# A change to a kernel

A Trainium2 kernel in Tile. Each change is traced through the code before it is run; then its result is given, and at the end why.

## The kernel

This version passes the check below. Parts that the changes do not touch are left out, as marked.

~~~python
from contextlib import ExitStack
import numpy as np
import concourse.bacc as bacc
import concourse.bass as bass
import concourse.tile as tile
from concourse import mybir
from concourse._compat import with_exitstack
from concourse.bass_utils import run_bass_kernel_spmd
F32 = mybir.dt.float32
AF = mybir.ActivationFunctionType
ALU = mybir.AluOpType
AX = mybir.AxisListType
PSUM = bass.MemoryType.PSUM
P = 128
B, S, C = 8, 64, 256
NT = B * S
NI = NT // P
H = 16
M, CY = 1601, 128
KT = (M + P - 1) // P
# ... lines 21 to 24 left out
def _rows(w):
    k, n = w.shape
    kc = -(-k // P)
    if kc * P != k:
        w = np.concatenate([w, np.zeros((kc * P - k, n), w.dtype)], 0)
    return np.ascontiguousarray(w.reshape(kc, P, n).transpose(1, 0, 2)).reshape(P, kc * n)
def _heads(w):
    return np.ascontiguousarray(w.transpose(1, 0, 2)).reshape(w.shape[1], -1)
# ... lines 33 to 41 left out
def _v_slots(w, d):
    order = [h for pair in _slot_heads(d) for h in pair]
    return np.ascontiguousarray(w.reshape(*w.shape[:-1], H, d)[..., order, :]).reshape(w.shape)
def _o_slots(w, d):
    pairs = _slot_heads(d)
    per = P // d
    order = [pairs[sh * per + s][hh] for sh in range(len(pairs) // per) for hh in range(2) for s in range(per)]
    return np.ascontiguousarray(w.reshape(H, d, -1)[order]).reshape(w.shape)
def _wk_slots(w, d):
    hpc = P // d
    out = np.zeros((P, H, CY), w.dtype)
    for h in range(H):
        r = (h % hpc) * d
        out[r : r + d, h, :] = w[:, h * d : (h + 1) * d].T
    return out.reshape(P, H * CY)
def _wv_slots(w, d):
    hpc = P // d
    out = np.zeros((CY, H, P), w.dtype)
    for h in range(H):
        r = (h % hpc) * d
        out[:, h, r : r + d] = w[:, h * d : (h + 1) * d]
# ... lines 63 to 68 stand in the diff
    p = np.arange(P)
    parts = {}
    parts["ident"] = np.eye(P)
# ... lines 72 to 77 stand in the diff
    pos = np.arange(S, dtype=np.float32)
    sign = np.where(p % 2 == 0, -1.0, 1.0)[:, None]
    inv = (np.float32(1.0) / np.float32(10000.0) ** (np.arange(0, 16, 2, dtype=np.float32) / np.float32(16))).astype(np.float32)
    ang = (pos[:, None] * inv[None, :]).astype(np.float32).astype(np.float64)
    a0 = ang[:, (p % 16) // 2].T
    a0 = np.concatenate([a0] * 4, 1)
    parts["r0c"], parts["r0s"] = np.cos(a0), np.sin(a0) * sign
    th = (np.float32(1.0) / np.float32(10000.0) ** (np.arange(P, dtype=np.float32) / np.float32(P))).astype(np.float32)
    ang = (pos[:, None] * th[None, :]).astype(np.float32).astype(np.float64)
    a2 = [ang[:, (c * P + p) // 2].T for c in (0, 0, 1, 1)]
    parts["r2c"] = np.concatenate([np.cos(a) for a in a2], 1)
    parts["r2s"] = np.concatenate([np.sin(a) * sign for a in a2], 1)
    at, n = {}, 0
    for k, v in parts.items():
        at[k] = (n, v.shape[1])
        n += v.shape[1]
    return np.ascontiguousarray(np.concatenate([np.asarray(v, np.float32) for v in parts.values()], 1)), at
def _layout(z):
    a = {}
    a["x"] = np.ascontiguousarray(z["x"].reshape(NI, P, C).transpose(1, 0, 2)).reshape(P, NI * C)
    ctx = z["ctx_512"]
    pad = np.concatenate([ctx, np.zeros((B, KT * P - M, CY), ctx.dtype)], 1)
    pad = np.concatenate([pad, np.ones((B, KT * P, 1), ctx.dtype)], 2)
    a["cn"] = np.ascontiguousarray(pad.reshape(B, KT, P, CY + 1).transpose(0, 2, 1, 3)).reshape(B, P, KT * (CY + 1))
    a["ct"] = np.ascontiguousarray(ctx.transpose(0, 2, 1))
    f = "L0_xattn_"
    for s, short in ((f + "a1_", "a1"), (f + "a2_", "a2")):
        a[short + "wq"] = _rows(_heads(z[s + "wq"]))
        if short == "a1":
            a["a1wk"] = _rows(_heads(z[s + "wk"]))
            a["a1wv"] = _rows(_v_slots(_heads(z[s + "wv"]), 32))
        else:
            a["a2wk"] = _wk_slots(_heads(z[s + "wk"]), 32)
            a["a2wv"] = _wv_slots(_heads(z[s + "wv"]), 32)
        a[short + "li1"] = _rows(_o_slots(z[s + "li1_w"], 32) if short == "a1" else z[s + "li1_w"])
        a[short + "li2"] = _rows(z[s + "li2_w"])
        a[short + "li3"] = _rows(z[s + "li3_w"])
    w = z["L0_attn_Wqkv"]
    wq, wk, wv = w[:, :C], w[:, C : 2 * C], w[:, 2 * C :]
    a["b0q"] = np.concatenate([_rows(wq), _rows(_swap(wq))], 1)
    a["b0k"] = np.concatenate([_rows(wk), _rows(_swap(wk))], 1)
    a["b0vo"] = np.concatenate([_rows(_v_slots(wv, 16)), _rows(_o_slots(z["L0_attn_Wo"], 16))], 1)
    f = "L0_ffn_"
    a["f0g"] = _rows(z[f + "Wg"])
    a["f0up"] = np.stack([np.concatenate([_rows(u), _rows(v)], 1) for u, v in zip(z[f + "W1"], z[f + "W2"])])
    a["f0dn"] = np.stack([_rows(u) for u in z[f + "W3"]])
    a["f0s1"], a["f0s2"], a["f0s3"] = _rows(z[f + "Ws1"]), _rows(z[f + "Ws2"]), _rows(z[f + "Ws3"])
    f = "L1_xattn_"
    a["x1q"] = _rows(z[f + "Wq"])
    a["x1kv"] = np.concatenate([_rows(np.ascontiguousarray(z[f + "Wk"].T)), z[f + "Wv"]], 1)
    f = "L1_attn_"
    t = {k: _rows(np.ascontiguousarray(z[f + k].T)) for k in ("Wk", "Wv", "Wr", "Wo")}
    a["r1a"] = np.concatenate([t["Wk"], t["Wv"]], 1)
    a["r1b"] = np.concatenate([t["Wr"], t["Wo"]], 1)
    a["f1g"] = _rows(z["L1_ffn_w_router"])
    a["f1up"] = np.stack([_rows(u) for u in z["L1_ffn_w1"]])
    a["f1dn"] = np.stack([_rows(u) for u in z["L1_ffn_w2"]])
    f = "L2_xattn_"
    a["x2q"] = _rows(z[f + "Wq"])
    a["x2k"] = _wk_slots(z[f + "Wk"], 64)
    a["x2v"] = _wv_slots(z[f + "Wv"], 64)
    a["x2o"] = _rows(z[f + "Wo"])
    f = "L2_attn_"
    wq, wk = (np.ascontiguousarray(z[f + k].T) for k in ("Wq", "Wk"))
    wv, wu = (np.ascontiguousarray(z[f + k].T) for k in ("Wv", "Wu"))
    a["b2q"] = np.concatenate([_rows(wq), _rows(_swap(wq))], 1)
    a["b2k"] = np.concatenate([_rows(wk), _rows(_swap(wk))], 1)
    a["b2vo"] = np.concatenate([_rows(_v_slots(wv, 16)), _rows(_o_slots(wu, 16))], 1)
    f = "L2_ffn_"
    a["f2g"] = _rows(np.ascontiguousarray(z[f + "gate_w"].T))
    a["f2w"] = np.stack([
        np.concatenate([_rows(u), _rows(v), _rows(d)], 1)
        for u, v, d in zip(z[f + "w1"], z[f + "w3"], z[f + "w2"])
    ])
    a["f2s"] = np.concatenate([_rows(z[f + k]) for k in ("sw1", "sw3", "sw2")], 1)
# ... lines 153 to 161 stand in the diff
    a["b3vo"] = np.concatenate([_rows(_v_slots(z[f + "Wv"], 16)), _rows(_o_slots(z[f + "Wd"], 16))], 1)
    f = "L3_ffn_"
    gates = np.concatenate([z[f + "gate_w"], z[f + "shared_gate_w"]], 0)
    a["f3g"] = _rows(np.ascontiguousarray(gates.T))
    a["f3w"] = np.stack([
        np.concatenate([_rows(u), _rows(d)], 1) for u, d in zip(z[f + "w_gate_up"], z[f + "w_down"])
    ])
    for k, s in (("f3s1", "shared_w_gate"), ("f3s2", "shared_w_up"), ("f3s3", "shared_w_down")):
        a[k] = _rows(np.ascontiguousarray(z[f + s].T))
    cols = {}
    for s in ("a1", "a2"):
        for k in ("lnx_g", "lnx_b", "lny_g", "lny_b", "ln3_g", "ln3_b", "li2_b"):
            cols[f"{s}{k}"] = z[f"L0_xattn_{s}_{k}"]
    bq = z["L0_attn_bqkv"]
    cols["b0q"], cols["b0k"] = bq[:C], bq[C : 2 * C]
    cols["b0qs"], cols["b0ks"] = _swap(bq[:C]), _swap(bq[C : 2 * C])
    cols["x1bq"], cols["x1bk"] = z["L1_xattn_bq"], z["L1_xattn_bk"]
    for k in ("time_decay", "time_first", "time_mix_k", "time_mix_v", "time_mix_r"):
        cols[k] = z["L1_attn_" + k]
    cols["f2b1"], cols["f2b3"] = z["L2_ffn_b1"].reshape(-1), z["L2_ffn_b3"].reshape(-1)
# ... lines 182 to 184 left out
    at, n, parts = {}, 0, []
    for k, v in cols.items():
        c = _pcol(v)
        at[k] = (n, c.shape[1])
        n += c.shape[1]
        parts.append(c)
    a["cols"] = np.ascontiguousarray(np.concatenate(parts, 1))
    rows = {
# ... lines 193 to 196 left out
        "f1b": "L1_ffn_bias", "x2o": "L2_xattn_bo", "b2u": "L2_attn_bu", "f2sb2": "L2_ffn_sb2", "b3d": "L3_attn_bd",
    }
    rows = {k: z[v].reshape(C) for k, v in rows.items()}
    rows["b0v"], rows["b3v"] = _v_slots(bq[2 * C :], 16), _v_slots(z["L3_attn_bv"], 16)
    a["rows"] = np.ascontiguousarray(np.stack(list(rows.values())))
    a["const"], cat = _constants()
    return a, at, {k: i for i, k in enumerate(rows)}, cat
@with_exitstack
def perceiver(ctx: ExitStack, tc: tile.TileContext, d, col_at, row_at, const_at, out):
    nc = tc.nc
    keep = ctx.enter_context(tc.tile_pool(name="keep", bufs=1))
    wpool = ctx.enter_context(tc.tile_pool(name="w", bufs=6))
    rpool = ctx.enter_context(tc.tile_pool(name="r", bufs=4))
    nat = ctx.enter_context(tc.tile_pool(name="nat", bufs=3))
    small = ctx.enter_context(tc.tile_pool(name="small", bufs=4))
    tpool = ctx.enter_context(tc.tile_pool(name="t", bufs=2))
    X = keep.tile([P, NI, C], F32, tag="X", name="X")
    nc.sync.dma_start(X.rearrange("p i c -> p (i c)"), d["x"])
    const = keep.tile([P, d["const"].shape[1]], F32, tag="const", name="const")
    nc.sync.dma_start(const, d["const"])
    cols = keep.tile([P, d["cols"].shape[1]], F32, tag="cols", name="cols")
# ... lines 218 to 222 left out
    def K(name):
        n, w = const_at[name]
        return const[:, n : n + w]
    def col(name, c=0):
        n, _ = col_at[name]
        return cols[:, n + c : n + c + 1]
    ident = K("ident")
    def weight(name, e=None):
        src = d[name] if e is None else d[name][e]
        n = src.shape[1]
        assert n <= WSLOT, (name, n)
        t = wpool.tile([P, WSLOT], F32, tag="w", name=f"w_{name}_{e}")
        nc.sync.dma_start(t[:, :n], src)
        return t[:, :n]
    def chunks(w, n):
        return w.rearrange("p (k n) -> p k n", n=n)
# ... lines 239 to 244 left out
    def evac(dst, src):
        turn[0] ^= 1
        if turn[0]:
            nc.scalar.copy(dst, src)
        else:
            nc.vector.tensor_copy(dst, src)
# ... lines 251 to 258 left out
    def normed(src, name="xn"):
        dst = nat.tile([P, NI, C], F32, tag="nat", name=name)
        for i in range(NI):
            normed_tile(dst[:, i, :], src[:, i, :])
        return dst
    def bc_rows(r):
        return r.unsqueeze(1).to_broadcast([P, NI, C])
    def transposed(ps, src, *affines):
        pairs = affines or (None,)
        dsts = [tpool.tile([P, C // P, NT], F32, tag="T", name="T") for _ in pairs]
        for c in range(C // P):
            t = ps.tile([P, 512], F32, tag="ps", name="pst")
            for i in range(NI):
                nc.tensor.transpose(t[:, i * P : (i + 1) * P], src[:, i, c * P : (c + 1) * P], ident)
            for dst, pair in zip(dsts, pairs):
                if pair is None:
                    evac(dst[:, c, :], t)
                else:
                    nc.vector.tensor_scalar(dst[:, c, :], t, col(pair[0], c), col(pair[1], c), ALU.mult, ALU.add)
        return dsts if affines else dsts[0]
    def lin_T(ps, w, src, n, done, size=None):
        kc = src.shape[1]
        for c in range(-(-n // P)):
            m = min(P, n - c * P)
            t = ps.tile([P, 512], F32, tag="ps", name="psl")
            for k in range(kc):
                nc.tensor.matmul(t[:m, :NT], w[:, k, c * P : c * P + m], src[:, k, :], start=k == 0, stop=k == kc - 1)
            done(c, t[:m, :NT])
    def lin_nat(ps, w, srcT, done):
        kc, n = w.shape[1], w.shape[2]
        for i in range(NI):
            t = ps.tile([P, 512], F32, tag="ps", name="psn")
            for k in range(kc):
                nc.tensor.matmul(t[:, :n], srcT[:, k, i * P : (i + 1) * P], w[:, k, :], start=k == 0, stop=k == kc - 1)
            done(i, t[:, :n])
# ... lines 294 to 305 left out
    def self_pools(key):
        return (
            tc.tile_pool(name="ps", bufs=4, space=PSUM), tc.tile_pool(name="psS", bufs=1, space=PSUM),
            tc.tile_pool(name="psO", bufs=1, space=PSUM), tc.tile_pool(name=key, bufs=2),
        )
    def turned_tile(ps, pool, src, *affines):
        t = ps.tile([P, 512], F32, tag="ps", name="pst")
# ... lines 313 to 315 left out
        for n, pair in enumerate(affines or (None,)):
            dst = pool.tile([P, C // P, P], F32, tag=f"xT{n}", name="xT")
# ... lines 318 to 329 left out
    def self_attention(ps, psS, psO, pool, begin, project, wv, wo, dim, done, bv=None, future=False):
# ... lines 331 to 334 left out
        hm = nhp * 2
# ... lines 336 to 345 left out
        def values(i):
            src = st[i]["src"]
            pv = ps.tile([P, 512], F32, tag="ps", name="psv")
            for k in range(src.shape[1]):
                nc.tensor.matmul(pv[:, : H * dim], src[:, k, :], wv[:, k, :], start=k == 0, stop=k == src.shape[1] - 1)
            for b in range(2):
                half = slice(b * S, (b + 1) * S)
                v3 = lambda x: x[half, : H * dim].rearrange("p (j x) -> p j x", x=2 * dim)
                dst = vzs[i % 3][half, :, b, : 2 * dim]
# ... lines 355 to 361 left out
        def score(i):
            qz, kT = st[i]["qz"], st[i]["kT"]
            x = psS.tile([P, 1024], F32, tag="S", name="psS")
            for c in range(nch):
                for hp in range(nhp):
                    for b in range(2):
                        tok = slice(b * S, (b + 1) * S)
                        for g in range(2):
                            rows = slice(g * 64, g * 64 + 64)
                            at = g * 512 + (c * nhp + hp) * P + b * S
                            pair = qz[rows, 2 * c + b, 2 * hp : 2 * hp + 2, :].rearrange("p h s -> p (h s)")
                            nc.tensor.matmul(x[:, at : at + S], pair, kT[rows, c, tok], start=True, stop=True)
            x3 = x.rearrange("p (j s) -> p j s", s=S)
# ... lines 375 to 377 left out
            pr = pool.tile([P, 16, S], F32, tag="pr", name="pr")
# ... lines 379 to 395 left out
            pT = pool.tile([P, 8, P], F32, tag="pT", name="pT")
            for g, eng in ((0, nc.scalar.copy), (1, nc.vector.tensor_copy)):
                t = ps.tile([P, 512], F32, tag="ps", name="psp")
# ... lines 399 to 426 left out
            t = ps.tile([P, 512], F32, tag="ps", name="pso")
# ... lines 428 to 432 left out
            oT = pool.tile([P, nsh * 2, P], F32, tag="oT", name="oT")
# ... lines 434 to 438 left out
        def leave(i):
            oT = st[i]["oT"]
            t = ps.tile([P, 512], F32, tag="ps", name="psn")
            n = nsh * 2
            for k in range(n):
                nc.tensor.matmul(t[:, :C], oT[:, k, :], wo[:, k, :], start=k == 0, stop=k == n - 1)
            done(i, t[:, :C])
            st[i].clear()
        wavefront(begin, enter, score, turn, answer, turn_out, leave)
    def rope_qk(ps, pool, xT, wq, wk, rope, shift=None):
        a = ps.tile([P, 512], F32, tag="ps", name="psq")
        u = ps.tile([P, 512], F32, tag="ps", name="psw")
# ... lines 451 to 464 left out
    def spread(pool, q, hm, nch):
        n = hm.shape[1]
        qz = pool.tile([P, nch * 2, n, S], F32, tag="qz", name="qz")
# ... lines 468 to 475 left out
    HALF = ((0, 7), (7, KT))
    FLASH = {mybir.EngineType.PE, mybir.EngineType.Activation, mybir.EngineType.DVE}
# ... lines 478 to 481 left out
    def load_T(pool, b):
        t = pool.tile([P, M], F32, tag="ct", name="ct")
        nc.sync.dma_start(t, d["ct"][b])
        return t
    def keys(kt):
        return min(P, M - kt * P)
    def flash(ps, psS, psO, pool, tiles):
        units = [(t, n) for t in range(len(tiles)) for n in range(2)]
        st = [dict() for _ in tiles]
        un = [dict() for _ in units]
        later = []
        def scores(u):
            t, n = units[u]
            tl, s = tiles[t], st[t]
            if n == 0:
                s["nm"] = small.tile([P, 4], F32, tag="nm", name="nm", bufs=6)
            nm = s["nm"]
            lo, hi = HALF[n][0] * P, min(M, HALF[n][1] * P)
            x = psS.tile([P, 1024], F32, tag="S", name="psS")
            for at in range(lo, hi, 512):
                to = min(at + 512, hi)
                tl["scores"](at, to, x[:, at - lo : to - lo])
            nc.vector.tensor_reduce(nm[:, n : n + 1], x[:, : hi - lo], AX.X, ALU.max, negate=True)
            if tl.get("shift") is not None:
                nc.vector.tensor_scalar(nm[:, n : n + 1], nm[:, n : n + 1], tl["shift"], tl["shift"], ALU.subtract, ALU.add)
            if n == 1:
                nc.vector.tensor_tensor(nm[:, 2:3], nm[:, 0:1], nm[:, 1:2], ALU.min)
            un[u]["x"] = x
        def weigh(u):
            t, n = units[u]
            nm = st[t]["nm"]
            lo, hi = HALF[n][0] * P, min(M, HALF[n][1] * P)
            pr = pool.tile([P, 7 * P], F32, tag="P", name="P", bufs=3)
            nc.scalar.activation(pr[:, : hi - lo], un[u]["x"][:, : hi - lo], AF.Exp, bias=nm[:, 2 * n : 2 * n + 1])
            if n == 1:
                nc.scalar.activation(nm[:, 3:4], nm[:, 0:1], AF.Exp, bias=nm[:, 2:3], scale=-1.0)
            un[u]["pr"] = pr
        def turned(u):
            t, n = units[u]
            k0, k1 = HALF[n]
            pr = un[u]["pr"]
            pT = pool.tile([P, 7, P], F32, tag="pT", name="pT", bufs=3)
            for g, eng in ((k0, nc.scalar.copy), (k0 + 4, nc.vector.tensor_copy)):
                kts = list(range(g, min(g + 4, k1)))
                x = ps.tile([P, 512], F32, tag="ps", name="psp")
                for j, kt in enumerate(kts):
                    nc.tensor.transpose(x[: keys(kt), j * P : (j + 1) * P], pr[:, (kt - k0) * P : (kt - k0) * P + keys(kt)], ident)
                whole = [kt for kt in kts if keys(kt) == P]
                m = len(whole)
                eng(pT[:, g - k0 : g - k0 + m, :], x[:, : m * P].rearrange("p (j x) -> p j x", x=P))
                if m < len(kts):
                    eng(pT[: keys(kts[-1]), g - k0 + m, :], x[: keys(kts[-1]), m * P : (m + 1) * P])
            un[u]["pT"] = pT
        def summed(u):
            t, n = units[u]
            tl, s = tiles[t], st[t]
            if n == 0:
                s["oa"] = psO.tile([P, 512], F32, tag="oa", name="psav")
            oa = s["oa"]
            tl["av"](oa[:, n * CO : (n + 1) * CO], un[u]["pT"], range(*HALF[n]))
            un[u].clear()
            if n == 0:
                s["u0"] = pool.tile([P, CO], F32, tag="u0", name="u0")
                return
            u0 = s["u0"]
            nc.scalar.activation(u0, oa[:, :CO], AF.Copy, scale=s["nm"][:, 3:4])
            u1 = pool.tile([P, CO + 1], F32, tag="u1", name="u1")
            nc.vector.tensor_tensor(u1[:, :CO], oa[:, CO : 2 * CO], u0, ALU.add)
            nc.vector.reciprocal(u1[:, CO : CO + 1], u1[:, CY : CY + 1])
            more = tl["done"](u1[:, :CY], u1[:, CO : CO + 1])
            if more:
                later.append(more)
        n = len(units)
        with tc.manual_schedule(engines=FLASH):
# ... lines 556 to 558 left out
                    for f in tiles[units[i + 2][0]].get("before", {}).get(units[i + 2][1], ()):
# ... lines 560 to 573 left out
    def flash_pools(key):
        return (
            tc.tile_pool(name="ps", bufs=2, space=PSUM), tc.tile_pool(name="psS", bufs=2, space=PSUM),
            tc.tile_pool(name="psO", bufs=2, space=PSUM), tc.tile_pool(name=key + "f", bufs=2),
        )
    def cross_attention(ps, psS, psO, pool, qT, wk, wv, dim, scale, outT, ln=None):
# ... lines 580 to 583 left out
        cns, cts, qks, oTs, os = {}, {}, {}, {}, {}
        def fetch(b):
            cns[b] = load_nat(pool, b)
            if not ln:
                cts[b] = load_T(pool, b)
# ... lines 589 to 604 left out
        def turn_context(b, g):
            if g == 0:
                cts[b] = pool.tile([P, M], F32, tag="ct", name="ct")
            kts = list(range(g, min(g + 4, KT)))
            t = ps.tile([P, 512], F32, tag="ps", name="psc")
# ... lines 610 to 613 left out
        def ask(b, g):
            if g == 0:
                qks[b] = pool.tile([P, H * S], F32, tag="qk", name="qk")
            t = ps.tile([P, 512], F32, tag="ps", name="psqk")
            for j in range(8):
                h = 8 * g + j
                nc.tensor.matmul(t[:, j * S : (j + 1) * S], wk3[:, h, :], qT[:, h // hpc, b * S : (b + 1) * S], start=True, stop=True)
            nc.scalar.activation(qks[b][:, g * 512 : (g + 1) * 512], t, AF.Copy, scale=scale)
        def answer(b):
            t = ps.tile([P, 512], F32, tag="ps", name="pso")
            for c in range(nch):
                for hh in range(hpc):
                    h = c * hpc + hh
                    nc.tensor.matmul(
                        t[:, c * S : (c + 1) * S], wv3[:, h, :], oTs[b][:, h * S : (h + 1) * S], start=hh == 0, stop=hh == hpc - 1
                    )
            nc.vector.tensor_copy(outT[:, :, b * S : (b + 1) * S], t[:, : nch * S].rearrange("p (c s) -> p c s", s=S))
        def turn_out(b, g):
            if g == 0:
                oTs[b] = pool.tile([P, H * S], F32, tag="oT", name="oT")
            t = ps.tile([P, 512], F32, tag="ps", name="psot")
            for j in range(4):
                nc.tensor.transpose(t[:, j * P : (j + 1) * P], os[b, g][:, j, :], ident)
            dst = oTs[b][:, g * 512 : (g + 1) * 512]
            if ln:
                nc.scalar.activation(dst, t, AF.Identity, bias=col(ln[1]), scale=col(ln[0]))
            else:
                nc.scalar.copy(dst, t)
        def tile_of(b, j):
            g = j // 4
            def scores(lo, hi, t):
                nc.tensor.matmul(t, qks[b][:, j * P : (j + 1) * P], cts[b][:, lo:hi], start=True, stop=True)
            def av(t, pT, kts):
                for kt in kts:
                    n = keys(kt)
                    nc.tensor.matmul(t, pT[:n, kt - kts[0], :], cns[b][:n, kt, :], start=kt == kts[0], stop=kt == kts[-1])
# ... lines 650 to 658 left out
            before = {0: [], 1: []}
            if b + 1 < B:
                at = {(0, 1): [lambda: fetch(b + 1)], (6, 0): [lambda: ask(b + 1, 0)], (6, 1): [lambda: ask(b + 1, 1)]}
                if ln:
                    at[1, 1] = [lambda: center(b + 1)]
                    at[2, 1] = [lambda: square(b + 1)]
                    for g4 in range(4):
                        at[4 + g4 // 2, g4 % 2] = [lambda g4=g4: turn_context(b + 1, 4 * g4)]
                for n in range(2):
                    before[n] = at.get((j, n), [])
            return dict(scores=scores, av=av, done=done, before=before)
        fetch(0)
        if ln:
            center(0)
            square(0)
            for g4 in range(4):
                turn_context(0, 4 * g4)
# ... lines 676 to 681 stand in the diff
        for i in range(NI):
            for k in range(C // P):
                nc.tensor.matmul(t[:, i * n : (i + 1) * n], srcT[:, k, i * P : (i + 1) * P], w[:, k, :], start=k == 0, stop=k == C // P - 1)
        lg = pool.tile([P, NI, n], F32, tag="lg", name="lg")
        nc.vector.tensor_copy(lg, t[:, : NI * n].rearrange("p (i n) -> p i n", n=n))
        return lg
    def wide_e(x, e):
        return x.unsqueeze(2).to_broadcast([P, NI, e])
    def softmax_e(pool, lg, e):
        sc = pool.tile([P, NI, e], F32, tag="sc", name="sc")
        m = pool.tile([P, NI], F32, tag="gm", name="gm")
        nc.vector.tensor_reduce(m, lg, AX.X, ALU.max)
        nc.vector.tensor_tensor(sc, lg, wide_e(m, e), ALU.subtract)
        nc.scalar.activation(sc, sc, AF.Exp)
        s = pool.tile([P, NI], F32, tag="gs", name="gs")
        nc.vector.tensor_reduce(s, sc, AX.X, ALU.add)
        r = pool.tile([P, NI], F32, tag="gr", name="gr")
        nc.vector.reciprocal(r, s)
        nc.vector.tensor_tensor(sc, sc, wide_e(r, e), ALU.mult)
        return sc
    def top2(pool, sc, e):
        ei = K("eiota")[:, :e].unsqueeze(1).to_broadcast([P, NI, e])
        hots, vals = [], []
        left = sc
        for n in range(2):
            m = pool.tile([P, NI], F32, tag=f"m{n}", name=f"m{n}")
            nc.vector.tensor_reduce(m, left, AX.X, ALU.max)
# ... lines 709 to 712 left out
            nc.vector.tensor_reduce(ix, eq, AX.X, ALU.min)
# ... lines 714 to 717 left out
            if n == 0:
                left = pool.tile([P, NI, e], F32, tag="left", name="left")
                nc.vector.scalar_tensor_tensor(left, hot, -3.0e38, sc, ALU.mult, ALU.add)
        return hots, vals
    def gated(ps, pool, srcT, wg, wu, wd, n, done, bg=None, bu=None):
        nh = -(-n // P)
        hT = pool.tile([P, nh, NT], F32, tag=f"hT{nh}", name="hT")
        kc = C // P
        for c in range(nh):
            m = min(P, n - c * P)
            tg = ps.tile([P, 512], F32, tag="ps", name="psg")
            tu = ps.tile([P, 512], F32, tag="ps", name="psu")
# ... lines 730 to 732 left out
            sg = pool.tile([P, NT], F32, tag="sg", name="sg")
# ... lines 734 to 736 left out
            else:
                nc.scalar.activation(sg[:m], tg[:m], AF.Silu, bias=bg(c))
                nc.vector.scalar_tensor_tensor(hT[:m, c, :], tu[:m], bu(c), sg[:m], ALU.add, ALU.mult)
        for i in range(NI):
            t = ps.tile([P, 512], F32, tag="ps", name="psd")
# ... lines 742 to 745 left out
    def into_X(i, t):
# ... lines 747 to 751 left out
    def add_row_to_X(name):
        nc.vector.tensor_tensor(X, X, bc_rows(row(name)), ALU.add)
    def general(n=8):
        return tc.tile_pool(name="ps", bufs=n, space=PSUM)
# ... lines 756 to 763 left out
    with tc.tile_pool(name="l0res", bufs=1) as res:
# ... lines 765 to 767 left out
        wq, wk, wv = (chunks(weight("a1" + k), 512) for k in ("wq", "wk", "wv"))
        li1 = chunks(weight("a1li1"), C)
        g1, b1, r1 = row("ln1_g"), row("ln1_b"), row("a1li1_b")
        ps, psS, psO, pool = self_pools("a1")
        with ps as ps, psS as psS, psO as psO, pool as pool:
# ... lines 773 to 782 left out
            def project(i):
                xT, yT = turned_tile(ps, pool, xns[i], ("a1lnx_g", "a1lnx_b"), ("a1lny_g", "a1lny_b"))
                q = ps.tile([P, 512], F32, tag="ps", name="psq")
                proj_tile(q, wq, xT, 4)
                k = ps.tile([P, 512], F32, tag="ps", name="psk")
                proj_tile(k, wk, yT, 4)
                qz = spread(pool, q.rearrange("p (c s) -> p c s", s=P), K("hm32"), 4)
                kT = pool.tile([P, 4, P], F32, tag="kT", name="kT")
# ... lines 791 to 795 left out
        with general() as ps, tc.tile_pool(name="m1", bufs=1) as mp:
# ... lines 797 to 801 left out
        with tc.tile_pool(name="a2o", bufs=1) as op:
            oT = op.tile([P, 4, NT], F32, tag="oT", name="oT2")
            with tc.tile_pool(name="a2", bufs=1) as pool:
                wq, wk, wv, li1 = (weight("a2" + k) for k in ("wq", "wk", "wv", "li1"))
                qT = pool.tile([P, 4, NT], F32, tag="qT", name="qT")
# ... lines 807 to 809 left out
                ps, psS, psO, fp = flash_pools("a2")
                with ps as ps, psS as psS, psO as psO, fp as fp:
                    cross_attention(ps, psS, psO, fp, qT, wk, wv, 32, 32 ** -0.5, oT, ln=("a2lny_g", "a2lny_b"))
            with general() as ps, tc.tile_pool(name="m2", bufs=1) as mp:
# ... lines 814 to 818 left out
    def small_attention(key, wq, wk, wvo, begin, xn, done, rope=None, bq=None, bk=None, bv=None):
        ps, psS, psO, pool = self_pools(key)
        with ps as ps, psS as psS, psO as psO, pool as pool:
# ... lines 822 to 824 left out
            for n, b in enumerate((bq, bk) if bq else ()):
                for c in range(2):
                    dst = shift[:, 2 * n + c, :]
# ... lines 828 to 838 left out
                    t = ps.tile([P, 512], F32, tag="ps", name="psq")
# ... lines 840 to 845 left out
    wq, wk, wvo = (chunks(weight(k), C) for k in ("b0q", "b0k", "b0vo"))
# ... lines 847 to 871 left out
    with general() as ps, tc.tile_pool(name="f0", bufs=2) as pool:
        wg = chunks(weight("f0g"), 8)
        xT = transposed(ps, normed(X))
# ... lines 875 to 879 left out
        r = pool.tile([P, NI], F32, tag="pr", name="pr")
# ... lines 881 to 891 left out
    with tc.tile_pool(name="x1", bufs=1) as pool:
        wq = chunks(weight("x1q"), C)
        wkv = weight("x1kv")
        wk, wv = chunks(wkv[:, : 2 * CY], CY), wkv[:, 2 * CY :]
        qT = pool.tile([P, 2, NT], F32, tag="qT", name="qT")
        qk = pool.tile([P, NT], F32, tag="qk", name="qk")
        qb = pool.tile([P, NI], F32, tag="qb", name="qb")
        oT = pool.tile([P, NT], F32, tag="oT", name="oT")
        with general() as ps:
            xT = transposed(ps, normed(X))
            lin_T(ps, wq, xT, C, lambda c, t: nc.scalar.activation(qT[:, c, :], t, AF.Identity, bias=col("x1bq", c)))
            lin_T(ps, wk, qT, CY, lambda c, t: evac(qk, t))
            t = ps.tile([P, 512], F32, tag="ps", name="psb")
# ... lines 905 to 908 left out
        ps, psS, psO, fp = flash_pools("x1")
        with ps as ps, psS as psS, psO as psO, fp as fp:
            ctx_of = {}
            def fetch(i):
                for j in range(2):
                    cn = fp.tile([P, KT, CO], F32, tag="cn", name="cn", bufs=4)
                    nc.sync.dma_start(cn.rearrange("p k c -> p (k c)"), d["cn"][2 * i + j])
                    ct = fp.tile([P, M], F32, tag="ct", name="ct", bufs=4)
                    nc.sync.dma_start(ct, d["ct"][2 * i + j])
                    ctx_of[2 * i + j] = cn, ct
            def tile_of(i):
                def scores(lo, hi, t):
                    for j in range(2):
                        at = (2 * i + j) * S
                        nc.tensor.matmul(t[j * S : (j + 1) * S], qk[:, at : at + S], ctx_of[2 * i + j][1][:, lo:hi], start=True, stop=True)
# ... lines 924 to 935 left out
                        t = ps.tile([P, 512], F32, tag="ps", name="psot")
# ... lines 937 to 945 left out
    with general() as ps, tc.tile_pool(name="r1", bufs=1) as pool:
        NC_ = C // P
        wkv, wro = chunks(weight("r1a"), C), chunks(weight("r1b"), C)
        xT = transposed(ps, normed(X))
# ... lines 950 to 958 left out
        for n, (k, w, dst) in enumerate((("k", wkv[:, 0:2], kk), ("v", wkv[:, 2:4], vv), ("r", wro[:, 0:2], rr))):
# ... lines 960 to 971 left out
        n0, _ = col_at["time_decay"]
# ... lines 973 to 982 left out
        for j in range(6):
            s = 1 << j
            old, new = pp[j % 2], pp[1 - j % 2]
            lo, hi = (lambda x: g3(x)[:, :, : S - s]), (lambda x: g3(x)[:, :, s:])
# ... lines 987 to 1001 left out
        lo, hi = (lambda x: g3(x)[:, :, : S - 1]), (lambda x: g3(x)[:, :, 1:])
# ... lines 1003 to 1020 left out
    with general() as ps, tc.tile_pool(name="f1", bufs=2) as pool:
# ... lines 1022 to 1024 left out
        xT = transposed(ps, xn)
        sc = softmax_e(pool, logits(ps, pool, wg, xT), 8)
        hots, _ = top2(pool, sc, 8)
        sel = pool.tile([P, NI, 8], F32, tag="sel", name="sel")
# ... lines 1029 to 1031 left out
        t = ps.tile([P, 512], F32, tag="ps", name="pspos")
        for i in range(NI):
            for j in range(i + 1):
                nc.tensor.matmul(t[:, i * 8 : (i + 1) * 8], K("tri") if j == i else ones, sel[:, j, :], start=j == 0, stop=j == i)
        pos = pool.tile([P, NI, 8], F32, tag="pos", name="pos")
        nc.vector.scalar_tensor_tensor(pos, t[:, : NI * 8].rearrange("p (i e) -> p i e", e=8), 1.0, sel, ALU.add, ALU.mult)
        nc.vector.tensor_scalar(pos, pos, -1.0, None, ALU.add)
        put = pool.tile([P, NI, 8, CAP], F32, tag="put", name="put", bufs=1)
        get = pool.tile([P, NI, 8, P], F32, tag="get", name="get", bufs=1)
        for i in range(NI):
            for g in range(2):
                t = ps.tile([P, 512], F32, tag="ps", name="psget")
                for j in range(4):
                    e = 4 * g + j
                    nc.vector.tensor_scalar(put[:, i, e, :], K("iota"), pos[:, i, e : e + 1], None, ALU.is_equal)
                    dw = pool.tile([P, CAP], F32, tag="dw", name="dw", bufs=4)
                    nc.gpsimd.tensor_scalar(dw, put[:, i, e, :], w[:, i, e : e + 1], 1.0, ALU.mult, ALU.mult)
                    nc.tensor.transpose(t[:, j * P : (j + 1) * P], dw, ident)
                evac(get[:, i, 4 * g : 4 * g + 4, :], t.rearrange("p (j x) -> p j x", x=P))
        xb = pool.tile([P, C // P, 8, CAP], F32, tag="xb", name="xb", bufs=1)
        for c in range(C // P):
            for g in range(2):
                t = ps.tile([P, 512], F32, tag="ps", name="psxb")
# ... lines 1055 to 1059 left out
                evac(xb[:, c, 4 * g : 4 * g + 4, :], t.rearrange("p (e s) -> p e s", s=CAP))
        ye = pool.tile([P, 8, C], F32, tag="ye", name="ye", bufs=1)
        for e in range(8):
            up, dn = chunks(weight("f1up", e), 1024), chunks(weight("f1dn", e), C)
            hT = pool.tile([P, 8, CAP], F32, tag="hT", name="hT")
            for g in range(2):
                t = ps.tile([P, 512], F32, tag="ps", name="psh")
# ... lines 1067 to 1071 left out
            t = ps.tile([P, 512], F32, tag="ps", name="psy")
            for f in range(8):
                nc.tensor.matmul(t[:, :C], hT[:, f, :], dn[:, f, :], start=f == 0, stop=f == 7)
            evac(ye[:, e, :], t[:, :C])
        add_row_to_X("f1b")
        for i in range(NI):
            t = ps.tile([P, 512], F32, tag="ps", name="psc")
            for e in range(8):
                nc.tensor.matmul(t[:, :C], get[:, i, e, :], ye[:, e, :], start=e == 0, stop=e == 7)
            into_X(i, t[:, :C])
    def plain_cross(key, dim, scale):
        nch = H * dim // P
        with tc.tile_pool(name=key, bufs=1) as pool:
            wq, wk, wv, wo = (weight(key + k) for k in "qkvo")
            qT = pool.tile([P, nch, NT], F32, tag="qT", name="qT")
            oT = pool.tile([P, nch, NT], F32, tag="oTall", name="oTall")
            with general() as ps:
                xT = transposed(ps, normed(X))
                lin_T(ps, chunks(wq, H * dim), xT, H * dim, lambda c, t: evac(qT[:, c, :], t))
            ps, psS, psO, fp = flash_pools(key)
# ... lines 1092 to 1099 stand in the diff
    attend_into_X("b2", (wq[:, 0:2], wq[:, 2:4]), (wk[:, 0:2], wk[:, 2:4]), wvo, "b2u", rope=(K("r2c"), K("r2s")))
    with general() as ps, tc.tile_pool(name="f2", bufs=2) as pool:
        wg = chunks(weight("f2g"), 8)
        b2 = pool.tile([8, C], F32, tag="b2", name="b2", bufs=1)
        nc.sync.dma_start(b2, d["f2b"])
        xT = transposed(ps, normed(X))
        sc = softmax_e(pool, logits(ps, pool, wg, xT), 8)
        hots, _ = top2(pool, sc, 8)
        w = pool.tile([P, NI, 8], F32, tag="wt", name="wt")
        nc.vector.tensor_tensor(w, hots[0], hots[1], ALU.add)
        nc.vector.tensor_tensor(w, w, sc, ALU.mult)
        t = ps.tile([P, 512], F32, tag="ps", name="pswt")
        for i in range(NI):
            nc.tensor.transpose(t[:8, i * P : (i + 1) * P], w[:, i, :], ident)
        wT = pool.tile([8, NT], F32, tag="wT", name="wT", bufs=1)
        nc.vector.tensor_copy(wT, t[:8])
        add_row_to_X("f2sb2")
        for i in range(NI):
            t = ps.tile([P, 512], F32, tag="ps", name="psb2")
            nc.tensor.matmul(t[:, :C], wT[:, i * P : (i + 1) * P], b2, start=True, stop=True)
            into_X(i, t[:, :C])
        for e in range(-1, 8):
            ww = chunks(weight("f2s") if e < 0 else weight("f2w", e), C)
            b1, b3, n = ("f2sb1", "f2sb3", 0) if e < 0 else ("f2b1", "f2b3", 2 * e)
            gated(
                ps, pool, xT, ww[:, 0:2], ww[:, 2:4], ww[:, 4:6], C,
# ... lines 1126 to 1132 stand in the diff
        wg = chunks(weight("f3g"), 17)
        xT = transposed(ps, normed(X))
        lg = logits(ps, pool, wg, xT)
        gate = pool.tile([P, NI], F32, tag="gate", name="gate")
        nc.scalar.activation(gate, lg[:, :, 16], AF.Sigmoid)
        sc = softmax_e(pool, lg[:, :, :16], 16)
        hots, (m1, m2) = top2(pool, sc, 16)
        r = pool.tile([P, NI], F32, tag="pr", name="pr")
        nc.vector.tensor_tensor(r, m1, m2, ALU.add)
        nc.vector.reciprocal(r, r)
        w = pool.tile([P, NI, 16], F32, tag="wt", name="wt")
        nc.vector.tensor_tensor(w, hots[0], hots[1], ALU.add)
        nc.vector.tensor_tensor(w, w, sc, ALU.mult)
        nc.vector.tensor_tensor(w, w, wide_e(r, 16), ALU.mult)
        gated(
            ps, pool, xT, chunks(weight("f3s1"), 704), chunks(weight("f3s2"), 704), chunks(weight("f3s3"), C), 704,
            into_X_by(lambda i: gate[:, i : i + 1]),
        )
        for e in range(16):
            ww = weight("f3w", e)
            gu = chunks(ww[:, : 2 * C], C)
            gated(
                ps, pool, xT, gu[:, :, :P], gu[:, :, P:], chunks(ww[:, 2 * C :], C), P,
                into_X_by(lambda i: w[:, i, e : e + 1]),
            )
    for i in range(NI):
        nc.sync.dma_start(out[i * P : (i + 1) * P, :], X[:, i, :])
def kernel(**inputs):
# ... lines 1161 to 1163 left out
    for name, a in arrays.items():
        a = np.ascontiguousarray(a)
        named[f"in_{name}_dram"] = a
        aps[name] = nc.dram_tensor(f"in_{name}_dram", a.shape, mybir.dt.from_np(a.dtype), kind="ExternalInput").ap()
    out = nc.dram_tensor("out_0_dram", (NT, C), F32, kind="ExternalOutput").ap()
# ... lines 1169 to 1171 left out
    return r.results[0]["out_0_dram"].reshape(B, S, C)
~~~

## The check

Each version is built for the chip and then run in the instruction-level simulator with its race detector on. The run must end, and the outputs must be finite and agree with the reference within bounds. A version can fail by a data race, a semaphore race, a deadlock, NaN or inf, wrong values, a read of memory that it has not written, or a refusal by the build. The simulator fills memory that was never written with NaN and refuses most reads of bytes that still belong to an earlier tile. Tile gives a tile its slot at its first write; tiles of one tag take their slots in the order in which the code first writes them, while other ready work may be reordered; a deadlock over slots is found when the kernel is built.

## Change 1, to the kernel above

~~~diff
--- before.py
+++ after.py
@@ -63,6 +63,8 @@
     return out.reshape(CY, H * P)
 def _swap(w):
     return np.ascontiguousarray(w.reshape(*w.shape[:-1], -1, 2)[..., ::-1]).reshape(w.shape)
+def _halves_swapped(w):
+    return np.ascontiguousarray(w.reshape(*w.shape[:-1], -1, 2, P // 2)[..., ::-1, :]).reshape(w.shape)
 def _pcol(v):
     return np.ascontiguousarray(v.reshape(-1, P).T)
 def _constants():
@@ -72,6 +74,11 @@
     parts["tri"] = (p[:, None] < p[None, :]).astype(np.float64)
     parts["hm16"] = (p[:, None] % 64 // 16 == np.arange(4)[None, :]) * 0.25
     parts["hm32"] = (p[:, None] % 64 // 32 == np.arange(2)[None, :]) * 32 ** -0.5
+    sel = np.zeros((P, 2, P))
+    for n in range(2):
+        sel[4 * n + p // 32, n, p] = 1.0
+    parts["sel32"] = sel.reshape(P, 2 * P)
+    parts["own16"] = (p[:, None] // 16 % 2 == p[None, :] // S).astype(np.float64)
     parts["future"] = (np.arange(S)[None, :] > (p % S)[:, None]).astype(np.float64)
     parts["iota"] = np.broadcast_to(p.astype(np.float64), (P, P))
     parts["eiota"] = np.broadcast_to(np.arange(16) - BIG, (P, 16))
@@ -153,9 +160,9 @@
     a["f2b"] = z[f + "b2"]
     f = "L3_xattn_"
     wkv = np.ascontiguousarray(z[f + "Wkv"].T)
-    a["x3q"] = _rows(np.ascontiguousarray(z[f + "Wq"].T))
-    a["x3k"] = _wk_slots(wkv[:, :C], 16)
-    a["x3v"] = _wv_slots(wkv[:, C:], 16)
+    wq = np.ascontiguousarray(z[f + "Wq"].T)
+    a["x3q"] = _rows(np.concatenate([wq, _halves_swapped(wq)], 1))
+    a["x3kv"] = np.concatenate([wkv[:, :C], _halves_swapped(wkv[:, :C]), wkv[:, C:]], 1)
     a["x3o"] = _rows(np.ascontiguousarray(z[f + "Wo"].T))
     f = "L3_attn_"
     a["b3qk"] = np.concatenate([_rows(z[f + "Wq"]), _rows(z[f + "Wk"])], 1)
@@ -676,6 +683,168 @@
         ask(0, 0)
         ask(0, 1)
         flash(ps, psS, psO, pool, [tile_of(b, j) for b in range(B) for j in range(NTL)])
+    CUT = ((0, 448, 896), (896, 1249, M))
+    def narrow_attention(ps, psS, psO, pool, q, wkv, outT):
+        hm = K("hm16")
+        cts, qzs, kTs, vs, quads = {}, {}, {}, {}, {}
+        units = [(b, c, n, j) for b in range(B) for c in range(2) for n in range(2) for j in range(4)]
+        un = [dict() for _ in units]
+        flip = [0]
+        def out_of(dst, src):
+            flip[0] ^= 1
+            (nc.scalar.copy if flip[0] else nc.vector.tensor_copy)(dst, src)
+        def fetch(b):
+            if b < B:
+                cts[b] = load_T(pool, b)
+        def ask(b):
+            qzs[b] = qz = pool.tile([P, 4, 4, S], F32, tag="qz", name="qz")
+            for m in range(4):
+                nc.gpsimd.tensor_scalar(qz[:, :, m, :], q[:, :, b * S : (b + 1) * S], hm[:, m : m + 1], None, ALU.mult)
+        def key_part(b, c, n, h):
+            if (c, n, h) == (0, 0, 0):
+                kTs[b] = pool.tile([P, 2, M], F32, tag="kT", name="kT")
+            lo, hi = CUT[n][h : h + 2]
+            t = ps.tile([P, 512], F32, tag="ps", name="psk")
+            nc.tensor.matmul(t[:, : hi - lo], wkv[:, h * C + c * P : h * C + (c + 1) * P], cts[b][:, lo:hi], start=True, stop=True)
+            out_of(kTs[b][:, c, lo:hi], t[:, : hi - lo])
+        def value_part(b, k):
+            if k == 0:
+                vs[b] = pool.tile([P, KT + 1, C], F32, tag="v", name="v")
+            t = ps.tile([P, 512], F32, tag="ps", name="psv")
+            kts = range(k, min(k + 2, KT))
+            for kt in kts:
+                at = (kt - k) * C
+                n = keys(kt)
+                nc.tensor.matmul(t[:n, at : at + C], cts[b][:, kt * P : kt * P + n], wkv[:, 2 * C : 3 * C], start=True, stop=True)
+            n = keys(kts[-1])
+            m = len(kts)
+            out_of(vs[b][:n, k : k + m, :], t[:n, : m * C].rearrange("p (k c) -> p k c", c=C))
+        prep = [lambda b, c=c, n=n, h=h: key_part(b, c, n, h) for c in range(2) for n in range(2) for h in range(2)]
+        prep += [lambda b, k=k: value_part(b, k) for k in range(0, KT, 2)]
+        def scores(u):
+            b, c, n, j = units[u]
+            if n == 0 and j == 0:
+                quads[b, c] = dict(
+                    nm=small.tile([P, 3, 4], F32, tag="nm3", name="nm3"), sums=small.tile([P, 2, 4], F32, tag="sums", name="sums")
+                )
+            nm = quads[b, c]["nm"]
+            x = psS.tile([P, 2, 512], F32, tag="S", name="psS")
+            w = CUT[n][1] - CUT[n][0]
+            if n == 1:
+                nc.vector.memset(x[:, 1, w - 1 : w], -3.0e38)
+            for h in range(2):
+                lo, hi = CUT[n][h : h + 2]
+                rows = slice(64 * ((j // 2) ^ h), 64 * ((j // 2) ^ h) + 64)
+                pair = qzs[b][rows, 2 * h + c, 2 * (j % 2) : 2 * (j % 2) + 2, :].rearrange("p h s -> p (h s)")
+                nc.tensor.matmul(x[:, h, : hi - lo], pair, kTs[b][rows, c, lo:hi], start=True, stop=True)
+            nc.vector.tensor_reduce(nm[:, n, j : j + 1], x[:, :, :w], AX.XY, ALU.max, negate=True)
+            if n == 1:
+                nc.vector.tensor_tensor(nm[:, 2, j : j + 1], nm[:, 0, j : j + 1], nm[:, 1, j : j + 1], ALU.min)
+            un[u]["x"] = x
+        def weigh(u):
+            b, c, n, j = units[u]
+            qd = quads[b, c]
+            w = CUT[n][1] - CUT[n][0]
+            pr = pool.tile([P, 7 * P], F32, tag="P", name="P", bufs=3)
+            nc.scalar.activation(
+                pr[:, : 2 * w].rearrange("p (h x) -> p h x", h=2), un[u]["x"][:, :, :w], AF.Exp,
+                bias=qd["nm"][:, 2 * n, j : j + 1], accum_out=qd["sums"][:, n, j : j + 1],
+            )
+            un[u]["pr"] = pr
+        def turned(u):
+            b, c, n, j = units[u]
+            k0, k1 = HALF[n]
+            pr = un[u]["pr"]
+            if j == 0:
+                quads[b, c]["pT"] = pool.tile([P, 4, 7, P], F32, tag="pT4", name="pT4")
+            pT = quads[b, c]["pT"]
+            for g, eng in ((k0, nc.scalar.copy), (k0 + 4, nc.vector.tensor_copy)):
+                kts = list(range(g, min(g + 4, k1)))
+                x = ps.tile([P, 512], F32, tag="ps", name="psp")
+                for i, kt in enumerate(kts):
+                    nc.tensor.transpose(x[: keys(kt), i * P : (i + 1) * P], pr[:, (kt - k0) * P : (kt - k0) * P + keys(kt)], ident)
+                whole = [kt for kt in kts if keys(kt) == P]
+                m = len(whole)
+                eng(pT[:, j, g - k0 : g - k0 + m, :], x[:, : m * P].rearrange("p (j x) -> p j x", x=P))
+                if m < len(kts):
+                    eng(pT[: keys(kts[-1]), j, g - k0 + m, :], x[: keys(kts[-1]), m * P : (m + 1) * P])
+            un[u].clear()
+        def summed(u):
+            b, c, n, j = units[u]
+            if j < 3:
+                return []
+            qd = quads[b, c]
+            if n == 0:
+                qd["oa"] = psO.tile([P, 512], F32, tag="oa", name="psav")
+            oa, pT = qd["oa"], qd["pT"]
+            kts = range(*HALF[n])
+            for kt in kts:
+                m = keys(kt)
+                for g in range(4):
+                    nc.tensor.matmul(
+                        oa[32 * g : 32 * g + 32, n * P : (n + 1) * P], vs[b][:m, kt, c * P + 32 * g : c * P + 32 * g + 32],
+                        pT[:m, g, kt - kts[0], :], start=kt == kts[0], stop=kt == kts[-1],
+                    )
+            if n == 0:
+                return []
+            nm, sums = qd["nm"], qd["sums"]
+            w = small.tile([P, 12], F32, tag="w12", name="w12")
+            def weights():
+                nc.gpsimd.tensor_tensor(w[:, 8:12], nm[:, 2, :], nm[:, 0, :], ALU.subtract)
+                nc.scalar.activation(w[:, 8:12], w[:, 8:12], AF.Exp)
+                nc.gpsimd.tensor_tensor(w[:, 0:4], sums[:, 0, :], w[:, 8:12], ALU.mult)
+                nc.gpsimd.tensor_tensor(w[:, 0:4], w[:, 0:4], sums[:, 1, :], ALU.add)
+            def shares():
+                nc.vector.reciprocal(w[:, 4:8], w[:, 0:4])
+                nc.gpsimd.tensor_tensor(w[:, 0:4], w[:, 4:8], w[:, 8:12], ALU.mult)
+            def across():
+                t = ps.tile([P, 512], F32, tag="ps", name="psw")
+                nc.tensor.transpose(t[:8, :P], w[:, 0:8], ident)
+                wT = pool.tile([8, P], F32, tag="wT", name="wT")
+                nc.scalar.copy(wT, t[:8, :P])
+                qd["wT"] = wT
+            def over_channels():
+                t = ps.tile([P, 512], F32, tag="ps", name="pswb")
+                for i in range(2):
+                    nc.tensor.matmul(t[:, i * P : (i + 1) * P], K("sel32")[:8, i * P : (i + 1) * P], qd["wT"], start=True, stop=True)
+                wb = pool.tile([P, 2 * P], F32, tag="wb", name="wb")
+                nc.scalar.copy(wb, t[:, : 2 * P])
+                qd["wb"] = wb
+            def leave():
+                r = pool.tile([P, 2 * P], F32, tag="res", name="res")
+                nc.vector.tensor_tensor(r, oa[:, : 2 * P], qd["wb"], ALU.mult)
+                nc.gpsimd.tensor_tensor(r[:, :P], r[:, :P], r[:, P:], ALU.add)
+                nc.gpsimd.tensor_tensor(r[:, :P], r[:, :P], K("own16"), ALU.mult)
+                nc.gpsimd.tensor_tensor(outT[:, c, b * S : (b + 1) * S], r[:, :S], r[:, S:P], ALU.add)
+            return [weights, shares, across, over_channels, leave]
+        fetch(0)
+        fetch(1)
+        ask(0)
+        n = len(units)
+        later = {}
+        with tc.manual_schedule(engines=FLASH):
+            for f in prep:
+                f(0)
+            for i in range(-2, n + 6):
+                if 0 <= i + 2 < n:
+                    scores(i + 2)
+                if 0 <= i < n:
+                    turned(i)
+                if 0 <= i + 2 < n:
+                    weigh(i + 2)
+                if 0 <= i < n:
+                    b, k = i // 16, i % 16
+                    if k == 0:
+                        fetch(b + 2)
+                        if b + 1 < B:
+                            ask(b + 1)
+                    elif b + 1 < B:
+                        prep[k - 1](b + 1)
+                if 0 <= i - 1 < n:
+                    for at, f in enumerate(summed(i - 1)):
+                        later[i + 1 + at] = f
+                if i in later:
+                    later.pop(i)()
     def logits(ps, pool, w, srcT):
         n = w.shape[2]
         t = ps.tile([P, 512], F32, tag="ps", name="psg")
@@ -1092,8 +1261,7 @@
             with ps as ps, psS as psS, psO as psO, fp as fp:
                 cross_attention(ps, psS, psO, fp, qT, wk, wv, dim, scale, oT)
             with general() as ps:
-                if key == "x2":
-                    add_row_to_X("x2o")
+                add_row_to_X(key + "o")
                 lin_nat(ps, chunks(wo, C), oT, into_X)
     plain_cross("x2", 64, 64 ** -0.5)
     wq, wk, wvo = (chunks(weight(k), C) for k in ("b2q", "b2k", "b2vo"))
@@ -1126,7 +1294,18 @@
                 into_X if e < 0 else into_X_by(lambda i: w[:, i, e : e + 1]),
                 bg=lambda c: col(b1, n + c), bu=lambda c: col(b3, n + c),
             )
-    plain_cross("x3", 16, 0.25)
+    with tc.tile_pool(name="x3", bufs=1) as pool:
+        wq, wkv, wo = (weight("x3" + k) for k in ("q", "kv", "o"))
+        qT = pool.tile([P, 4, NT], F32, tag="qT", name="qT")
+        oT = pool.tile([P, 2, NT], F32, tag="oTall", name="oTall")
+        with general() as ps:
+            xT = transposed(ps, normed(X))
+            lin_T(ps, chunks(wq, 2 * C), xT, 2 * C, lambda c, t: evac(qT[:, c, :], t))
+        ps, psS, psO, fp = flash_pools("x3")
+        with ps as ps, psS as psS, psO as psO, fp as fp:
+            narrow_attention(ps, psS, psO, fp, qT, wkv, oT)
+        with general() as ps:
+            lin_nat(ps, chunks(wo, C), oT, into_X)
     wqk, wvo = chunks(weight("b3qk"), C), chunks(weight("b3vo"), C)
     attend_into_X("b3", wqk[:, 0:2], wqk[:, 2:4], wvo, "b3d", bq="b3bq", bk="b3bk", bv="b3v")
     with general() as ps, tc.tile_pool(name="f3", bufs=2) as pool:
~~~

### Trace

1. The hunks in order.
- Hunk 1: new host helper `_halves_swapped`, exchanging the two 64-column halves of every 128 columns.
- Hunk 2: constants `sel32` [128, 256] and `own16` [128, 128]; `const` grows by 1536 bytes per partition.
- Hunk 3: `x3q` becomes [128, 1024]; `x3kv` [128, 768] replaces `x3k` and `x3v`.
- Hunk 4: `narrow_attention`, with fp tags ct, qz, kT, v, P, pT4, wT, wb, res; small tags nm3, sums, w12; PSUM pools ps, psS, psO with two buffers each.
- Hunk 5: `add_row_to_X(key + "o")` loses its condition; only key "x2" remains and row "x2o" exists.
- Hunk 6: the x3 block with qT [128, 4, 512] and oT [128, 2, 512].

2. Space. In bytes per partition, fp holds ct 2×6404, qz 2×4096, kT 2×12808, v 2×14336, P 3×3584, pT4 2×14336, wT 2×512, wb 2×1024 and res 2×1024, about 119,800. The x3 pool adds 12,288; tpool 16,384, nat 12,288, X 4,096. `WSLOT` is left out, so no total can be formed. PSUM: ps 2 banks, psS 2×2, psO 2, eight in all.

3. The loop over `prep`. Keys give 2×2×2 = 8 entries; `range(0, KT, 2)` with KT = 13 gives k = 0, 2, …, 12, seven entries. That makes 15. `prep[k - 1]` for k = 1..15 indexes 0..14, so each batch gets all of them. `units` has 8×16 = 128 entries, matching `i // 16`.

4. Are kT and v written before they are read?
- Batch b+1's keys are written at i = 16b+1..16b+8; its first `scores` runs at i = 16b+14.
- The CUT ranges 0:448, 448:896, 896:1249, 1249:1601 cover all columns.
- Values: k = 10 covers kt 10 and 11 at 128 rows; k = 12 covers kt 12 with keys = 1601 − 1536 = 65, and `out_of` copies `t[:65, :256]`.
- `summed` reads `vs[b][:m, kt]` with the same m; index 13 is never read. The last value part is at i = 16b+15, ahead of the first sum for b+1 at i = 16b+20.

5. The padded score column. For n = 1, w = 353; h = 0 writes 353 columns, h = 1 writes 1601 − 1249 = 352. Column 352 of bank 1 is set by `nc.vector.memset(x[:, 1, w - 1 : w], -3.0e38)`. The following matmul with `start=True` writes columns 0..351. The Trainium skill, "PSUM — Partial Sum Buffer", states that first_mm clears the written bits over the bank but leaves the data readable. The reduce sees −3e38, and Exp gives 0, which adds nothing to `sums`. In `pr`, keys 896..1248 sit at 0..352, keys 1249..1600 at 353..704, and the pad at 705. `turned` reads up to 5×128 + 65 = 705 exclusive, contiguous in key order. For n = 0, 2w = 896 fills the tile.

6. Head mapping. With h = 1, kT comes from swapped weights, so rows 0:64 hold channels 64:128 of chunk c, and `qz[:, 2 + c]` is swapped alike. For j = 0, h = 0 uses rows 0:64 and h = 1 rows 64:128; both hold heads 0..3, and masks 0, 1 select heads 0, 1. For j = 2, h = 0 uses rows 64:128 and h = 1 rows 0:64, giving heads 4, 5. Unit j therefore holds heads 2j and 2j+1, which are channels 32j..32j+32, matching `vs[...][c * P + 32 * g : ...]`. The two row tiles write x[:, 0] and x[:, 1], different banks. `hm16` carries the 0.25 scale.

7. Accumulation in `oa`. Groups g = 0..3 write partitions 32g:32g+32, one quadrant each, and each starts at kt = kts[0]. The same skill page says groups in different quadrants of a bank are independent. The n = 1 start clears bits over columns 0:128 too, but that group has stopped and is only read by VectorE later. Both inputs of each matmul start at partition 0, with K = 128 or 65.

8. The combination. `nm[:, 2]` = −max overall; `w[:, 8:12]` = exp(m0 − M) ≤ 1. Half 0 is exponentiated with bias `nm[:, 0]`, half 1 with `nm[:, 2]`. Denominator = sums0·a + sums1, positive. Then `w[:, 4:8]` = 1/den and `w[:, 0:4]` = a/den. All of 0:8 is written before `across` transposes it. `sel32` row 4n + p//32 broadcasts these to channel p. `own16` keeps column half p//16 % 2, the head owning that channel. Every channel and token of `outT` is written over b and c.

9. Deferred steps. `summed` returns work for units 7 mod 8, at i = 8, 16, …, 128; keys i+1..i+5 never collide. The last are 129..133, and the loop ends at i = 133. `nm3` and `sums` have four slots for at most three live quads.

10. Slots in program order.
- `ps` tiles are each consumed within their step.
- psS: `x` of unit u is freed by `weigh(u)` in the same trip.
- P: at trip i, units i+1 and i+2 are live after `turned(i)`, with three slots.
- pT4: the tile of trip 0 is last read by `summed(3)` at i = 4; the tile two later is written at i = 8.
- oa: quad 0 is written at i = 4 and freed by `leave` at i = 13; quad 2 starts at i = 20.
- ct: `fetch(2)` at i = 0 takes the slot of cts[0], last read in the initial `prep`; cts[1] is read through i = 15 and `fetch(3)` comes at i = 16.
- qz: `ask(b+1)` at i = 16b reuses qz[b−1], last read at i = 16b−3.
- kT[b+1] at 16b+1 likewise; v[b+1] at 16b+9 follows v[b−1]'s last read at 16b.
Every reuse follows its last reader in code order, so no cycle forms from these lines. GpSimd is outside `FLASH`, but its work depends only on earlier items in this order.

11. Operand legality. GpSimd touches only SBUF: qz, q, hm, w, nm, sums, r, own16, outT. `leave` has one PSUM input on VectorE. The XY reduce and the Exp read two banks in one instruction, which the skill's "Advanced Engine Details and Errata" allows on trn2. `sums[:, n, j]` is written once by `accum_out` before `weights` reads it. The matmul output at partition 96 is among the positions 0/32/64/96. Stationary `pair` merges two adjacent 64-wide slots contiguously. Both VectorE inputs of the min start at partition 0.

12. Weighing. No fault follows from the printed lines. The riskiest new access is the reduce over `x[:, :, :353]`, whose last column no matmul writes; the memset line closes it. The residual risks are the unformed SBUF total and builder checks on the 32-partition outputs or `accum_out`. The forecast is a pass.

Verdict before the run: it passes the check (chance of passing: 66 in 100).

### Result

The version was refused by the build.

~~~text
ValueError: Not enough space for pool "x3f" with 117.125 kb per partition, max_allocated=0 in MemoryType.SB. There was 109.21875 kb per partition left
  Pool allocated at kernel.py:1305
  line 1349, in kernel: perceiver(tc, aps, col_at, row_at, const_at, out)
~~~

## Trying a fix

The message says that pool "x3f" wants 117.125 kb (119,936 bytes) per partition while 109.21875 kb (111,840) are left, a shortfall of 8,096. The x3f tiles sum to 119,832 bytes; rounding ct to 6,432 and kT to 12,832 adds 104, which gives the message's figure. The new `narrow_attention` tiles, opened beside the 12,288 bytes of qT and oT, set it off. A repair must release 8,096 bytes without breaking the overlap of batches. `oT` has exactly the shape of the "T" tiles, idle in this block: 4,096. Row 13 of `v` is never used: 2,048 over two slots. wb, res and wT are used once per eight trips, so one slot each suffices: 1,024 + 1,024 + 512. Together 8,704. The deeper P and pT4 rotations stay.

~~~diff
--- before.py
+++ after.py
@@ -710,5 +710,5 @@
         def value_part(b, k):
             if k == 0:
-                vs[b] = pool.tile([P, KT + 1, C], F32, tag="v", name="v")
+                vs[b] = pool.tile([P, KT, C], F32, tag="v", name="v")
             t = ps.tile([P, 512], F32, tag="ps", name="psv")
             kts = range(k, min(k + 2, KT))
@@ -801,5 +801,5 @@
                 t = ps.tile([P, 512], F32, tag="ps", name="psw")
                 nc.tensor.transpose(t[:8, :P], w[:, 0:8], ident)
-                wT = pool.tile([8, P], F32, tag="wT", name="wT")
+                wT = pool.tile([8, P], F32, tag="wT", name="wT", bufs=1)
                 nc.scalar.copy(wT, t[:8, :P])
                 qd["wT"] = wT
@@ -808,9 +808,9 @@
                 for i in range(2):
                     nc.tensor.matmul(t[:, i * P : (i + 1) * P], K("sel32")[:8, i * P : (i + 1) * P], qd["wT"], start=True, stop=True)
-                wb = pool.tile([P, 2 * P], F32, tag="wb", name="wb")
+                wb = pool.tile([P, 2 * P], F32, tag="wb", name="wb", bufs=1)
                 nc.scalar.copy(wb, t[:, : 2 * P])
                 qd["wb"] = wb
             def leave():
-                r = pool.tile([P, 2 * P], F32, tag="res", name="res")
+                r = pool.tile([P, 2 * P], F32, tag="res", name="res", bufs=1)
                 nc.vector.tensor_tensor(r, oa[:, : 2 * P], qd["wb"], ALU.mult)
                 nc.gpsimd.tensor_tensor(r[:, :P], r[:, :P], r[:, P:], ALU.add)
@@ -1298,5 +1298,5 @@
         wq, wkv, wo = (weight("x3" + k) for k in ("q", "kv", "o"))
         qT = pool.tile([P, 4, NT], F32, tag="qT", name="qT")
-        oT = pool.tile([P, 2, NT], F32, tag="oTall", name="oTall")
+        oT = tpool.tile([P, C // P, NT], F32, tag="T", name="T")
         with general() as ps:
             xT = transposed(ps, normed(X))
~~~

The pool falls to 115,328 bytes and the room grows to 115,936, so it fits with 608 to spare. The slice `k : k + m` ends at 13 for the last value part. Each single-slot tile is last read before its next write eight trips later, and `oT` takes the T slot that the f2 block's xT has finished with. The main risk is a second fault in the new attention or a later pool, hidden so far by this refusal. Chance of passing: 77 in 100.

The patched version read memory that it had not written, or went out of bounds.

~~~text
RuntimeError: Attempt to read data for sbuf tensor pT4_13592 (id: 1680) accessed memory that's uninitialized
~~~

### A second try, on top of the first

The first fault is gone: the pools now fit, and a fault that the refusal had hidden shows. The message names a `pT4` tile read where nothing was written. `turned` stores its tile as `quads[b, c]["pT"]`, one name for both values of n. Units 0 to 3 (n = 0) fill the first tile, and `summed(3)` is due at i = 4. In that trip `turned(4)` runs first; its unit has j = 0 and n = 1 in the same quad, so it puts a new tile under "pT". `summed(3)` then reads all four groups of the new tile, of which only group 0 is written. Step 10 followed the slots, not the dictionary entry. A repair must keep both tiles by name: the key needs n. The other entries of a quad are not replaced before their readers.

~~~diff
--- before.py
+++ after.py
@@ -757,6 +757,6 @@
             pr = un[u]["pr"]
             if j == 0:
-                quads[b, c]["pT"] = pool.tile([P, 4, 7, P], F32, tag="pT4", name="pT4")
-            pT = quads[b, c]["pT"]
+                quads[b, c]["pT", n] = pool.tile([P, 4, 7, P], F32, tag="pT4", name="pT4")
+            pT = quads[b, c]["pT", n]
             for g, eng in ((k0, nc.scalar.copy), (k0 + 4, nc.vector.tensor_copy)):
                 kts = list(range(g, min(g + 4, k1)))
@@ -777,5 +777,5 @@
             if n == 0:
                 qd["oa"] = psO.tile([P, 512], F32, tag="oa", name="psav")
-            oa, pT = qd["oa"], qd["pT"]
+            oa, pT = qd["oa"], qd["pT", n]
             kts = range(*HALF[n])
             for kt in kts:
~~~

`summed(3)` now reads the tile that units 0 to 3 filled, and `summed(7)` the one of units 4 to 7. Two slots suffice: the tile begun at i = 0 is last read at i = 4 and its slot is rewritten at i = 8; space is unchanged. The head mapping, the weights of the two halves and the key ranges hold when recounted. What remains is a numeric or race fault that the uninitialised read still hid. Chance of passing: 86 in 100.

The patched version passed the check.

The run confirms the two mends together, though none of the five space cuts was tested alone, and the patched version was not run on a chip. The patch cures the fault: tiles fit, and each reader gets its own tile. It gives up the second slot of wb, res and wT. The "T" tiles are not "idle in this block": its own `xT` is one, idle only once `lin_T` has read it. The `pT4` rotation is not "deeper" either: it has the pool's default two slots, and only `P` has three. Nor was "the key needs n" compulsory; calling `summed(i - 1)` before `turned(i)` would also serve.

## Why change 1 failed

The message gives the first rule: a pool's slots, summed over its tags, must fit the space left when it opens. Before the change, `cross_attention` ran in this pool without the four-unit `pT4` tiles or a full set of keys and values per batch.

The second rule is Python's: a dictionary entry gives whatever was stored last, so Tile tracks the new tile, not the one that was meant. In `flash` each unit keeps its own `un[u]["pT"]`, which no later unit can replace.

On a chip. The build refuses this version, so no program exists and nothing reaches a chip.

The trace in hindsight. Step 2 sized the pool almost exactly, then stopped: "`WSLOT` is left out, so no total can be formed." A lower bound was printed. `_wk_slots` returns H×CY = 2048 columns and `weight` asserts `n <= WSLOT`, so six `w` slots take at least 49,152 bytes. Adding tpool 8,192 (its printed tag is 2×4,096, not the step's 16,384), nat 12,288, X 4,096, x3 12,288, `const` 7,512 and the pool's 119,936 gives 213,464. That exceeds the roughly 208 KiB (212,992 bytes) usable per the Trainium skill, "SBUF — State Buffer", before `cols`, `r` and `small`.

Step 10 is false too, where it says "the tile of trip 0 is last read by `summed(3)` at i = 4". In the version as changed, that tile was not read at all; the patched version makes the sentence true. Step 12's "No fault follows from the printed lines" is therefore false on both counts.

To carry over. When a change fills an SBUF pool with new large tiles and one pool's slot size is an unseen constant, bound it from below by the widest tile asserted to fit, and compare the sum of all open pools with the usable space. In a software-pipelined loop, check whether a dictionary entry naming a tile is rebound anywhere between the store and its delayed reader, earlier in the reader's own trip included.
